# A change to a kernel

A Trainium2 kernel in raw Bass. Each change is traced through the code before it is run; then its result is given, and at the end why.

## The inputs

From the reference program:

~~~python
kernel_name = 'mk_seq_postln_d2_jaxref_r8_47fc44'
~~~

The reference program's inputs, by name, type and shape:

~~~text
L0_attn_hidden_states: float32 [4, 256, 256]
L0_attn_Wq: float32 [3072, 256]
L0_attn_Wk: float32 [3072, 256]
L0_attn_Wv: float32 [2048, 256]
L0_attn_Wo: float32 [256, 2048]
L0_ffn_W1: float32 [1024, 256]
L0_ffn_W2: float32 [256, 1024]
L0_ffn_W3: float32 [1024, 256]
L1_attn_norm1_w: float32 [256]
L1_attn_wq: float32 [256, 128]
L1_attn_wk: float32 [256, 128]
L1_attn_wv: float32 [256, 256]
L1_attn_w_ig: float32 [256, 8]
L1_attn_b_ig: float32 [8]
L1_attn_w_fg: float32 [256, 8]
L1_attn_b_fg: float32 [8]
L1_attn_w_og: float32 [256, 256]
L1_attn_mh_w: float32 [256]
L1_attn_w_out: float32 [256, 256]
L1_attn_norm2_w: float32 [256]
L1_attn_w_gate: float32 [256, 1024]
L1_attn_w_up: float32 [256, 1024]
L1_attn_w_down: float32 [1024, 256]
L1_ffn_w_gate: int8 [256, 1024]
L1_ffn_w_up: int8 [256, 1024]
L1_ffn_w_down: int8 [1024, 256]
L1_ffn_s_gate: float32 [1024]
L1_ffn_s_up: float32 [1024]
L1_ffn_s_down: float32 [256]
~~~

## The kernel

This version passes the check below. Parts that the changes do not touch are left out, as marked.

~~~python
import math
import numpy as np
import concourse.bass as bass
from concourse import mybir
from contextlib import ExitStack
F32 = mybir.dt.float32
F32R = mybir.dt.float32r
I8 = mybir.dt.int8
ACT = mybir.ActivationFunctionType
ALU = mybir.AluOpType
AX = mybir.AxisListType
P = 128
B, S, D = 4, 256, 256
TOK = B * S
KT = D // P
TT = S // P
H, DN, DR, DV = 16, 128, 64, 128
HG = 4
NG = H // HG
SLOTS = NG * B
PIECE = 512
GP = 10
RING = 5
FF = 1024
FT = FF // P
SCALE = 1.0 / math.sqrt(DN)
LN_EPS = 1e-5
def attention(nc, keep, x_tok, x_T, w_att, w_ffn0, w2_raw, rope, ident_d, had_d):
    xTh, xTl, WBh, WBl, xres, ident = (keep[k] for k in ("xTh", "xTl", "WBh", "WBl", "xres", "ident"))
    QKh, QKl = keep["QKh"], keep["QKl"]
    rope_f = keep["stage"][:, 0:4 * PIECE].rearrange("p (a n) -> p a n", n=PIECE)
    with ExitStack() as ctx:
# ... lines 33 to 36 left out
        def sem(name):
            return ctx.enter_context(nc.semaphore(name))
# ... lines 39 to 44 left out
        rot_l = sb("rot_l", [P, 2, 2, S], F32R)
# ... lines 46 to 49 left out
        raw = sb("raw", [P, RING, PIECE], F32)
        WOh, WOl = sb("WOh", [P, 2, PIECE], F32R), sb("WOl", [P, 2, PIECE], F32R)
        w2t = sb("w2t", [P, FT, D], F32)
# ... lines 53 to 65 left out
        scr_q = nc.dram_tensor("scr_q", (2, 4, 32, HG, S), F32).ap()
        scr_k = nc.dram_tensor("scr_k", (2, 4, 32, HG, S), F32).ap()
        SC = [pb(f"SC{i}", [P, TT, S]) for i in range(2)]
        PT = pb("PT", [P, TT, S])
# ... lines 70 to 76 stand in the diff
        x_hi = sem("x_hi")
        x_split = sem("x_split")
        raw_in = [sem(f"raw_in{i}") for i in range(RING)]
# ... lines 80 to 85 stand in the diff
        rope_sum = sem("rope_sum")
        rope_hi = sem("rope_hi")
# ... lines 88 to 95 stand in the diff
        exp_ready = sem("exp_ready")
        rinv_ready = sem("rinv_ready")
        probs_ready = sem("probs_ready")
# ... lines 99 to 118 left out
        def weights(i, hi):
            return (WBh if hi else WBl)[:, i, :] if i < 8 else (WOh if hi else WOl)[:, i - 8, :]
        place, spare, butterflies = list(range(FT)), FT, []
        for step in (1, 2, 4):
            for i in range(FT):
                if not i & step:
# ... lines 125 to 131 stand in the diff
        def w2_tile(i):
            return w2t[:, i, :] if i < FT else keep["stage"][:, 4 * PIECE:4 * PIECE + D]
        def w_down(hi, i):
            return (QKh if hi else QKl)[:, 0, i, :]
        def x_chunk(hi, c):
            return (xTh if hi else xTl)[:, :, c * S:(c + 1) * S]
        block = ctx.enter_context(nc.Block())
        @block.sync
        def _(sp):
            def spill(s, k, i):
                scr, spilled = ((scr_q, spill_q), (scr_k, spill_k))[i]
                for part, src, done in ((0, rot_h, rope_hi), (1, rot_l, rope_lo)):
                    sp.wait_ge(done, 2 * s + i + 1)
                    for half in range(2):
                        sp.dma_start(scr[k % 2, 2 * part + half].rearrange("p j n -> j p n"),
# ... lines 147 to 161 stand in the diff
                sp.dma_start(raw[:, i, :], w_att[0, :, i, :]).then_inc(raw_in[i], 16)
            load_x(0)
            load_first(0)
            load_first(1)
            sp.dma_start(tables[:, :, :, :], rope).then_inc(tab_in, 16)
            for i in range(2, RING):
# ... lines 168 to 170 left out
            for i in range(RING):
                sp.wait_ge(w_split, i + 1)
                sp.dma_start(raw[:, i, :], w_att[0, :, RING + i, :]).then_inc(raw_in[i], 16)
                if i == 1:
                    spill(0, 0, 0)
                if i == 3:
                    spill(0, 0, 1)
# ... lines 178 to 220 stand in the diff
                n = len(lhs)
                for i, ((ah, al), (bh, bl)) in enumerate(zip(lhs, rhs)):
                    pe.matmul(out, ah, bh, start=(i == 0), stop=False)
# ... lines 224 to 255 stand in the diff
                                 [(WBh[:, 6 + t, :], WBl[:, 6 + t, :]) for t in range(KT)])
                last.then_inc(piece_ready, 1)
# ... lines 258 to 265 stand in the diff
                for t in range(TT):
                    q, keys = slice(t * P, (t + 1) * P), slice(S, 2 * S)
                    out = bank[:, t, :]
                    pe.matmul(out, QKh[:, par, j, q], QKh[:, par, j, keys], start=True, stop=False)
                    pe.matmul(out, QKh[:, par, j, q], QKl[:, par, j, keys], start=False, stop=False)
                    pe.matmul(out, QKl[:, par, j, q], QKh[:, par, j, keys], start=False, stop=False)
                    pe.matmul(out, Q2[:, par, j, q], K2[:, par, j, :], start=False, stop=False)
                    last = pe.matmul(out, Q2[:, par, j, q], K3[:, par, j, :], start=False, stop=True)
                last.then_inc(scores_ready, 1)
# ... lines 275 to 283 left out
            def values(u, s, k, j, first):
                if j == 0:
                    pe.wait_ge(part_split, 6 * s + 6)
# ... lines 287 to 289 left out
                heads = slice(j * DV, (j + 1) * DV)
                last = three(O[:, 0:S], [(Vh[:, k % 2, t, heads], Vl[:, k % 2, t, heads]) for t in range(TT)],
                             [(PTh[:, j % 2, t, :], PTl[:, j % 2, t, :]) for t in range(TT)])
                last.then_inc(head_ready, 1)
            def output(s, k, first):
                if k % 4 == 0:
                    pe.wait_ge(w_split, GP * ((s // 4 if isinstance(s, int) else group[0]) + 1))
# ... lines 297 to 299 left out
                for t in range(TT):
                    rows = slice(t * P, (t + 1) * P)
                    last = three(OUT[:, t, :], [(OTh[:, k % 2, j, rows], OTl[:, k % 2, j, rows]) for j in range(HG)],
# ... lines 303 to 305 left out
            def tail(q):
                bank = PJ[q % 3]
                if q < 3:
                    pe.wait_ge(part_split, 6 * SLOTS)
# ... lines 310 to 317 left out
                else:
                    pe.wait_ge(x_new, q - 3)
                    for f in range(KT):
                        for t in range(TT):
                            last = pe.transpose(bank[:, f * S + t * P:f * S + (t + 1) * P],
                                                xres[:, TT * (q - 4) + t, f * P:(f + 1) * P], ident[:, :])
                last.then_inc(tail_ready, 1)
            def emit(s, k):
# ... lines 326 to 336 stand in the diff
                    if j == 3 and k > 0:
                        output(s - 1, k - 1, first=(k == 1))
                    if k > 0 or j >= 2:
                        back = (s, k) if j >= 2 else (s - 1, k - 1)
                        values(u - 2, *back, (j - 2) % 4, first=(k == 0 and j == 2))
                    if k == 15:
# ... lines 343 to 350 stand in the diff
                group[0] = g + 1
                for k in range(2, 6):
                    emit(4 * g + k, k)
            for s in (14, 15):
                emit(s, s)
            last_u = 4 * SLOTS - 1
            turn_probs(last_u, 3, False)
            values(last_u - 1, SLOTS - 1, 15, 2, False)
            values(last_u, SLOTS - 1, 15, 3, False)
            tail(6)
            output(SLOTS - 1, 15, False)
        def part_dst(k, p, hi):
            if p < 6:
                return (QKh if hi else QKl)[:, k % 2, p - 2, :]
# ... lines 365 to 372 stand in the diff
                if p < 2:
                    act.wait_ge(rope_sum, 4 * s + 2 * p + 2)
                    if k > 0:
# ... lines 376 to 382 stand in the diff
                for t in range(TT):
                    last = act.activation(probs[:, j % 2, t, :], SC[j % 2][:, t, :], ACT.Exp, scale=SCALE,
                                          bias=nmax[:, j % 2, t:t + 1], accum_out=rsum[:, j % 2, t:t + 1])
# ... lines 386 to 392 left out
            def weight_piece(i, g, free):
                act.wait_ge(*free)
                act.wait_ge(raw_in[i % RING], 32 * g + 16 * (i // RING + 1))
                act.activation(weights(i, True), raw[:, i % RING, :], ACT.Copy).then_inc(w_hi, 1)
            def tail(q):
                act.wait_ge(tail_ready, q + 1)
                if q < 4:
                    act.wait_ge(rope_lo, 2 * SLOTS)
                    act.activation(rope_f[:, q, :], PJ[q % 3][:, :], ACT.Copy)
                    act.activation(w_down(True, q), PJ[q % 3][:, :], ACT.Copy).then_inc(tail_hi, 1)
# ... lines 403 to 409 stand in the diff
                    if k > 0 or j >= 2:
                        act.wait_ge(pT_ready, u - 1)
# ... lines 412 to 428 stand in the diff
                        for q in TAIL[j]:
# ... lines 430 to 436 stand in the diff
            for what, i in START_ACT:
                if what == "x":
                    act.wait_ge(x_in[i], 16)
                    act.activation(x_chunk(True, i), x_raw[:, i, :, :], ACT.Copy).then_inc(x_hi, 1)
# ... lines 441 to 446 stand in the diff
                emit(s, s, 0)
            with act.Fori(0, NG - 1) as g:
                for k in range(2, 6):
                    emit(4 * g + k, k, g + k // 4)
            for s in (14, 15):
                emit(s, s, NG - 1)
            last_u = 4 * SLOTS - 1
            pT(last_u, 3)
            oT(last_u - 1, 15, 2)
            oT(last_u, 15, 3)
            tail(6)
        @block.vector
# ... lines 459 to 465 stand in the diff
                        dve.wait_ge(tab_in, 32)
                    bank = PJ[BANK[p]][:, :].rearrange("p (c n) -> p c n", c=2)
                    for f in range(2):
                        table = tables[:, p, f:f + 1, :].broadcast_to([P, 2, S])
                        last = dve.tensor_tensor(rope_f[:, f, :].rearrange("p (c n) -> p c n", c=2), bank, table,
                                                 ALU.mult)
                    last.then_inc(rope_prod, 1)
                else:
                    dve.wait_ge(part_hi, 6 * s + p - 1)
                    dve.tensor_tensor(part_dst(k, p, False), PJ[BANK[p]][:, :],
                                      part_dst(k, p, True).bitcast(F32), ALU.subtract).then_inc(part_split, 1)
            def row_max(u, j):
                dve.wait_ge(scores_ready, u + 1)
# ... lines 479 to 497 left out
            def accumulate(s, k):
# ... lines 499 to 503 left out
                rows = slice(TT * (k % 4), TT * (k % 4) + TT)
# ... lines 505 to 519 left out
            def split_batch(c):
                dve.wait_ge(tail_hi, 5 + c)
                dve.tensor_tensor(x_chunk(False, c), PJ[(4 + c) % 3][:, :].rearrange("p (t n) -> p t n", t=KT),
                                  x_chunk(True, c).bitcast(F32), ALU.subtract).then_inc(xt_split, 1)
            def emit(s, k):
                for j in range(HG):
# ... lines 526 to 531 stand in the diff
                    if j == ACC_STEP and k > 1:
                        accumulate(s - 2, k - 2)
                    normalise(u, j)
                    if k > 0 or j >= 1:
# ... lines 536 to 541 stand in the diff
                    if k > 0 or j >= 2:
                        oT(u - 2, k if j >= 2 else k - 1, (j - 2) % 4)
                    if k == 15:
                        if j == 0:
                            norm_stats(0)
                        for q in TAIL[j]:
                            if q >= 4:
                                split_batch(q - 4)
                        if j == 1:
                            norm_apply(0)
                            norm_stats(1)
                        if j == 2:
                            norm_apply(1)
            dve.memset(mhalf[:, :], -0.5).then_inc(mh_set, 1)
            for what, i in START_DVE:
                if what == "x":
                    dve.wait_ge(x_hi, i + 1)
                    dve.tensor_tensor(x_chunk(False, i), x_raw[:, i, :, :], x_chunk(True, i).bitcast(F32),
                                      ALU.subtract).then_inc(x_split, 1)
                elif what == "w":
# ... lines 562 to 567 stand in the diff
                emit(s, s)
            with dve.Fori(0, NG - 1) as g:
                for k in range(2, 6):
                    emit(4 * g + k, k)
            for s in (14, 15):
                emit(s, s)
            last_u = 4 * SLOTS - 1
# ... lines 575 to 583 left out
        def _(pool):
            def rotate(s, k, p):
                pool.wait_ge(rope_prod, 2 * s + p + 1)
                if k > 0:
                    pool.wait_ge(rope_lo, 2 * s + p - 1)
# ... lines 589 to 616 stand in the diff
                for i in range(12 * s, 12 * s + 12):
                    dst, a, b, op = butterflies[i]
                    if i:
                        pool.wait_ge(tiles_done, i)
                    pool.tensor_tensor(w2_tile(dst), w2_tile(a), w2_tile(b), op).then_inc(tiles_done, 1)
            with pool.Fori(0, NG - 1) as g:
                for k in range(2, 6):
                    emit(4 * g + k, k, g + (k // 4))
            for s in (14, 15):
                emit(s, s, 3)
            pool.wait_ge(mh_set, 1)
            def split_down(q):
                pool.wait_ge(tail_hi, q + 1)
                pool.tensor_tensor(w_down(False, q), rope_f[:, q, :], w_down(True, q).bitcast(F32),
# ... lines 631 to 644 left out
HM, DQ, DH = 8, 16, 32
# ... lines 646 to 653 left out
def layers(nc, keep, wl_d, wg_d, bg_d, cols_d, mask_d, wm_d, w8_d, sdown_d, out_d):
    xTh, xTl, WBh, WBl, xres, ident, stage, QKh, QKl = (
        keep[k] for k in ("xTh", "xTl", "WBh", "WBl", "xres", "ident", "stage", "QKh", "QKl"))
    with ExitStack() as ctx:
# ... lines 658 to 661 left out
        def sem(name):
            return ctx.enter_context(nc.semaphore(name))
# ... lines 664 to 667 left out
        WI = sb("WI", [P, 12, PIECE], F32R)
        gate_w = WI[:, :, :].rearrange("p a n -> p (a n)")[:, 12 * PIECE - 4 * KT * WIDE:]
        WGh, WGl = (gate_w[:, i * 2 * KT * WIDE:(i + 1) * 2 * KT * WIDE].rearrange("p (t g n) -> p t g n", t=KT, g=2)
                    for i in range(2))
        raw = sb("raw2", [P, RING, PIECE])
        raw8_words = raw[:, 0:3, :].rearrange("p a n -> p (a n)").bitcast(mybir.dt.int32)
        raw8 = raw8_words.bitcast(I8).rearrange("p (a n) -> p a n", n=PIECE)
        x1 = sb("x1", [P, B * TT, D])
# ... lines 676 to 701 left out
        wg_f = stage1[:, 0:2 * KT * WIDE].rearrange("p (t g n) -> p t g n", t=KT, g=2)
        A = [a[:, :].rearrange("p (h n) -> p h n", h=HM) for a in (stage, stage1)]
        og_v = x1[:, :, :].rearrange("p (c t) d -> p c t d", c=B)
        scr_m = nc.dram_tensor("scr_m", (B, 32, S), F32).ap()
        UG = [pb(f"UG{i}") for i in range(4)]
        OUTS = pb("OUTS", (P, 2, 512))
# ... lines 708 to 718 left out
        wm_in = [sem(f"l_wm_in{i}") for i in range(RING)]
        ffn_sems = [{n: sem(f"f{i}_{n}") for n in ("up", "silu", "gated", "f_hi", "f_lo", "down")} for i in range(3)]
        xh_v = xTh[:, :, :].rearrange("p t (c n) -> p t c n", c=B)
        xl_v = xTl[:, :, :].rearrange("p t (c n) -> p t c n", c=B)
        res_v = xres[:, :, :].rearrange("p (c t) d -> p c t d", c=B)
        x1_v = x1[:, :, :].rearrange("p (c t) d -> p c t d", c=B)
        def settle(eng, *values):
            for v in values:
                if not isinstance(v, int):
# ... lines 728 to 782 left out
        def pe_T(pe, k, c):
# ... lines 784 to 786 left out
            elif k == 3:
# ... lines 788 to 790 left out
            if not (isinstance(n, int) and n == 0):
                pe.wait_ge(s_["xt_split"], n)
            for f in range(KT):
                for t in range(TT):
                    src = xs[:, t, f * P:(f + 1) * P] if k else res_v[:, c, t, f * P:(f + 1) * P]
                    last = pe.transpose(TB[:, f * S + t * P:f * S + (t + 1) * P], src, ident[:, :])
            last.then_inc(s_["xt_ready"], 1)
        W_COL = {1: C_N1, 2: C_N2}
        def act_hi(act, k, c):
# ... lines 800 to 802 left out
            tb = TB[:, :].rearrange("p (t n) -> p t n", t=KT)
            if k in W_COL:
                for f in range(KT):
# ... lines 806 to 810 left out
        def dve_lo(dve, k, c):
            n = N_T[k] + c
            dve.wait_ge(s_["xt_hi"], n + 1)
            tb = TB[:, :].rearrange("p (t n) -> p t n", t=KT)
            if k in W_COL:
                for f in range(KT):
# ... lines 817 to 822 left out
        T_STEP = {0: 5, 1: 6, 3: 5, 4: FT}
        AFTER = {0: 1, 1: 3, 2: 4}
        BEFORE = {0: 0, 1: 2, 2: 3}
        def w_up(kind, t, ht, which, hi=True):
            piece, at = 4 * t + ht // 2, (ht % 2) * 2 * P + which * P
            src = WI if kind == 2 else WBh if hi else WBl
            return src[:, piece, at:at + P]
        def w_down(kind, ht, hi=True):
            if kind == 2:
                return WI[:, FT + ht // 2, (ht % 2) * D:(ht % 2 + 1) * D]
            return (WDh if hi else WDl)[:, ht, :]
        def chunks(eng, kind, step, hook, first_hook=None):
            def chunk(c, first):
                for ht in range(FT):
# ... lines 837 to 842 left out
            with eng.Fori(1, B) as c:
                chunk(c, False)
        def ffn_pe(pe, kind, first_hook=None):
            q = ffn_sems[kind]
            def up(c, ht, first):
                if ht == 0 and not (first and kind == 0):
                    pe.wait_ge(s_["xt_split"], 1 if kind == 0 else N_T[BEFORE[kind]] + c + 1)
                if not (first and ht < 4):
                    pe.wait_ge(q["gated"], FT * c + ht - 3)
                for which in range(2):
                    out = UG[ht % 4][:, which * S:(which + 1) * S]
                    for t in range(KT):
                        wh = w_up(kind, t, ht, which)
                        pe.matmul(out, wh, xh_v[:, t, c, :], start=(t == 0), stop=False)
                        last = pe.matmul(out, wh, xl_v[:, t, c, :], start=False, stop=(kind == 2 and t == KT - 1))
                        if kind != 2:
                            last = pe.matmul(out, w_up(kind, t, ht, which, False), xh_v[:, t, c, :],
                                             start=False, stop=(t == KT - 1))
                last.then_inc(q["up"], 1)
            def down(c, ht, first):
                if ht == 1:
                    down(c, 0, first)
                pe.wait_ge(q["f_lo"], FT * c + ht + 1)
                if ht == 0 and not (first and kind == 0):
                    if kind == 2 and not first:
                        pe.wait_ge(s_["scaled"], c)
                    elif kind == 1 and first:
# ... lines 870 to 872 left out
                for t in range(TT):
                    rows = slice(t * P, (t + 1) * P)
                    out = OUTS[:, t, 0:D]
                    pe.matmul(out, fh[:, ht, rows], w_down(kind, ht), start=(ht == 0), stop=False)
                    last = pe.matmul(out, fl[:, ht, rows], w_down(kind, ht), start=False,
                                     stop=(kind == 2 and ht == FT - 1))
                    if kind != 2:
                        last = pe.matmul(out, fh[:, ht, rows], w_down(kind, ht, False), start=False,
                                         stop=(ht == FT - 1))
                last.then_inc(q["down"], 1)
            def step(c, ht, first):
# ... lines 884 to 886 left out
                elif ht < LAG and not first:
                    down(c - 1, ht + FT - LAG, False)
# ... lines 889 to 896 left out
            for ht in range(FT - LAG, FT):
                down(B - 1, ht, False)
        def ffn_act(act, kind, first_hook=None):
            q = ffn_sems[kind]
            def silu(c, ht, first):
                act.wait_ge(q["up"], FT * c + ht + 1)
                if not (first and ht < 2):
                    act.wait_ge(q["gated"], FT * c + ht - 1)
                scale = cols[:, C_SG + ht:C_SG + ht + 1] if kind == 2 else 1.0
                act.activation(ga[:, ht % 2, 0:S], UG[ht % 4][:, 0:S], ACT.Silu, scale=scale).then_inc(q["silu"], 1)
            def hi(c, ht):
                act.wait_ge(q["gated"], FT * c + ht + 1)
                act.activation(fh[:, ht, :], gb[:, ht % 2, 0:S], ACT.Copy).then_inc(q["f_hi"], 1)
            def step(c, ht, first):
# ... lines 911 to 913 left out
                elif not first:
                    hi(c - 1, FT - 1)
# ... lines 916 to 921 left out
            hi(B - 1, FT - 1)
        def add_out(dve, kind, c):
            q = ffn_sems[kind]
            dve.wait_ge(q["down"], FT * (c + 1))
            src = OUTS[:, :, 0:D]
            if kind == 1:
                dve.wait_ge(s_["x1_mid"], B)
            if kind == 2:
                dve.wait_ge(s_["x_added"], N_ADD[4] + c)
                dve.wait_ge(s_["xt_ready"], N_T[3] + B)
                dve.tensor_tensor(xs[:, :, :], src, sdown[:, :].rearrange("p (a d) -> p a d", a=1).broadcast_to([P, TT, D]),
                                  ALU.mult).then_inc(s_["scaled"], 1)
                dve.wait_ge(s_["scaled"], c + 1)
                src = xs[:, :, :]
            dve.tensor_tensor(res_v[:, c, :, :], src, res_v[:, c, :, :], ALU.add).then_inc(s_["x_added"], 1)
        def ffn_dve(dve, kind, first_hook=None):
            q = ffn_sems[kind]
            def gate(c, ht, first):
                dve.wait_ge(q["silu"], FT * c + ht + 1)
                if not (first and ht < 2):
                    dve.wait_ge(q["f_lo"], FT * c + ht - 1)
# ... lines 943 to 948 left out
            def lo(c, ht):
                dve.wait_ge(q["f_hi"], FT * c + ht + 1)
                dve.tensor_tensor(fl[:, ht, :], gb[:, ht % 2, 0:S], fh[:, ht, :].bitcast(F32),
                                  ALU.subtract).then_inc(q["f_lo"], 1)
            def step(c, ht, first):
# ... lines 954 to 956 left out
                elif not first:
                    lo(c - 1, FT - 1)
            chunks(dve, kind, step, lambda k, c, ht: dve_hook(dve, k, c, ht), first_hook)
            lo(B - 1, FT - 1)
# ... lines 961 to 968 left out
        def mlp_place(i, hi):
            if i < FT:
                return (WBh if hi else WBl)[:, i, :]
            at = slice(2 * (i - FT), 2 * (i - FT) + 2)
            return (WDh if hi else WDl)[:, at, :].rearrange("p a d -> p (a d)")
# ... lines 974 to 985 left out
        def ffn_pool(pool, kind, extra=None):
# ... lines 987 to 993 left out
            with pool.Fori(1, B) as c:
# ... lines 995 to 999 left out
        def _(sp):
# ... lines 1001 to 1004 left out
            sp.dma_start(stage1[:, 0:2 * KT * WIDE], wg_d).then_inc(s_["wg_in"], 16)
            sp.dma_start(raw[:, :, :], wl_d).then_inc(s_["wl_in"], 16)
            for i in range(RING):
                sp.wait_ge(s_["wl_split"], i + 1)
                sp.dma_start(raw[:, i, :], wm_d[:, i, :]).then_inc(wm_in[i], 16)
            def m_rows(c):
                if c > 1:
                    sp.wait_ge(s_["e_ready"], HM * (c - 1))
                src = scr_m[c:c + 1, 0:HM, :]
                sp.dma_start(A[c % 2][:, :, 0:S], src.broadcast_to([P, HM, S])).then_inc(a_in[c % 2], 16)
                sp.dma_start(A[c % 2][:, :, S:S + P], src[:, :, P:S].broadcast_to([P, HM, P])).then_inc(a_in[c % 2], 16)
            def more(lo_, hi_):
                for i in range(lo_, hi_):
                    sp.wait_ge(s_["wm_split"], i - RING + 1)
                    sp.wait_ge(wm_in[i % RING], 16 * (i // RING))
                    sp.dma_start(raw[:, i % RING, :], wm_d[:, i, :]).then_inc(wm_in[i % RING], 16)
# ... lines 1021 to 1025 left out
            more(RING, 10)
# ... lines 1027 to 1031 left out
            with sp.Fori(0, B) as c:
# ... lines 1033 to 1036 left out
        def _(pe):
            ffn_pe(pe, 0)
            def six(out, lhs, rhs):
                for t in range(KT):
                    pe.matmul(out, lhs[t][0], rhs[t][0], start=(t == 0), stop=False)
                    pe.matmul(out, lhs[t][0], rhs[t][1], start=False, stop=False)
                    last = pe.matmul(out, lhs[t][1], rhs[t][0], start=False, stop=(t == KT - 1))
                return last
            def x_parts(c):
                return [(xh_v[:, t, c, :], xl_v[:, t, c, :]) for t in range(KT)]
            def project_gates(c):
# ... lines 1048 to 1051 left out
                w = slice(96 - 32 * c, 96 - 32 * c + P)
                for n, out in enumerate(gate_sums):
                    for i in range(3 * KT):
                        t, (a, b) = i // 3, ((WGh, xh_v), (WGh, xl_v), (WGl, xh_v))[i % 3]
                        last = pe.matmul(out, a[:, t, n, w], b[:, t, c, :], start=(c == 0 and i == 0),
                                         stop=(c == B - 1 and i == 3 * KT - 1))
                last.then_inc(s_["gates_ready"], 1)
            def project(c):
                if c == 0:
                    pe.wait_ge(s_["wl_split"], LP - 1)
                for i in range(2):
                    if c:
                        pe.wait_ge(s_["qk_split"], 2 * c - 1 + i)
                    for n in range(2):
                        w = slice((2 * i + n) * P, (2 * i + n + 1) * P)
                        last = six(UG[i][:, n * S:(n + 1) * S], [(WLh[:, t, w], WLl[:, t, w]) for t in range(KT)],
                                   x_parts(c))
                    last.then_inc(s_["qk_ready"], 1)
                for t in range(TT):
                    if c:
                        pe.wait_ge(s_["og_ready"], 2 * (c - 1) + t + 1)
                    rows = slice(t * P, (t + 1) * P)
                    six(UG[2 + t][:, :], [(xh_v[:, f, c, rows], xl_v[:, f, c, rows]) for f in range(KT)],
                        [(WLh[:, 2 + f, :], WLl[:, 2 + f, :]) for f in range(KT)]).then_inc(s_["vog_ready"], 1)
            def rows_T():
                pe.wait_ge(s_["nm_ready"], 1)
                for i, row in enumerate((gr, nm)):
                    for t in range(TT):
                        at = (2 * i + t) * P
                        last = pe.transpose(X[:, at:at + P], row[:, t * P:(t + 1) * P], ident[:, :])
                last.then_inc(s_["rows_ready"], 1)
            def scores(c, h):
                r, n = slice(32 * (h % 4), 32 * (h % 4) + 32), (h // 4) * S
# ... lines 1085 to 1089 left out
                for keys, q, out in ((n, slice(n, n + S), bank[:, 0:S]), (n + P, slice(n + P, n + S), bank[:, S:S + P])):
# ... lines 1091 to 1111 left out
            def heads_T(c):
# ... lines 1113 to 1117 left out
                for f in range(KT):
# ... lines 1119 to 1122 left out
            def project_out(c):
# ... lines 1124 to 1126 left out
                for t in range(TT):
                    rows = slice(t * P, (t + 1) * P)
                    last = six(X[:, t * D:(t + 1) * D], [(hTh[:, f, rows], hTl[:, f, rows]) for f in range(KT)],
                               [(WLh[:, 4, f * D:(f + 1) * D], WLl[:, 4, f * D:(f + 1) * D]) for f in range(KT)])
# ... lines 1131 to 1147 left out
            project(0)
# ... lines 1149 to 1152 left out
            for c in range(1, B):
                project(c)
# ... lines 1155 to 1171 left out
        def _(act):
# ... lines 1173 to 1201 left out
            def decay(c, h):
# ... lines 1203 to 1206 left out
                e, a, at = ga[:, h % 2, :], A[c % 2], 32 * c + h
                act.activation(e[:, 0:S], a[:, h, 0:S], ACT.Exp, scale=-1.0, bias=gcol[:, 0, at:at + 1])
                act.activation(e[:, S:S + P], a[:, h, S:S + P], ACT.Exp, scale=-1.0,
                               bias=gcol[:, 1, at:at + 1]).then_inc(s_["e_ready"], 1)
# ... lines 1211 to 1231 left out
            def hoT(c):
# ... lines 1233 to 1235 left out
                for f in range(KT):
# ... lines 1237 to 1239 left out
            def mlp_hi(lo_, hi_):
                for i in range(lo_, hi_):
                    act.wait_ge(wm_in[i % RING], 16 * (i // RING + 1))
                    if i == 0:
                        act.wait_ge(ffn_sems[0]["down"], FT * B)
                    act.activation(mlp_place(i, True), raw[:, i % RING, :], ACT.Copy).then_inc(s_["wm_hi"], 1)
# ... lines 1246 to 1293 left out
        def _(dve):
# ... lines 1295 to 1358 left out
            def hoT(c):
                dve.wait_ge(s_["hoT_hi"], c + 1)
                for f in range(KT):
# ... lines 1362 to 1420 left out
        def _(pool):
# ... lines 1422 to 1450 left out
            def split_mlp(lo_, hi_):
                for i in range(lo_, hi_):
                    pool.wait_ge(s_["wm_hi"], i + 1)
                    pool.tensor_tensor(mlp_place(i, False), raw[:, i % RING, :], mlp_place(i, True).bitcast(F32),
# ... lines 1455 to 1473 left out
def _layout(i):
# ... lines 1475 to 1479 left out
    w_att = np.empty((NG, P, GP, PIECE), f)
    for g in range(NG):
        rot = [W[H * DN:].reshape(H, 2, DR // 2, D)[HG * g:HG * g + HG, half].reshape(P, D)
               for W in (Wq, Wk) for half in range(2)]
        w_att[g, :, 0:2] = by_kt(np.concatenate(rot).T)
        for pair in range(2):
            h = HG * g + 2 * pair
            w_att[g, :, 2 + 2 * pair:4 + 2 * pair] = by_kt(
                np.concatenate([W[n * DN:(n + 1) * DN] for n in (h, h + 1) for W in (Wq, Wk)]).T)
        w_att[g, :, 6:8] = by_kt(Wv[g * PIECE:(g + 1) * PIECE].T)
        w_att[g, :, 8:10] = Wo[:, g * PIECE:(g + 1) * PIECE].T.reshape(2, 2, P, D).transpose(2, 0, 1, 3).reshape(P, 2, PIECE)
    def gate_up(gate, up):
        both = np.stack([gate.reshape(D, FT, P), up.reshape(D, FT, P)], 2)
        return both.reshape(KT, P, 4, PIECE).transpose(1, 0, 2, 3).reshape(P, 8, PIECE)
# ... lines 1494 to 1515 left out
    return {
        "x_tok": x, "x_T": x.T, "w_att": w_att,
        "w_ffn0": gate_up(i["L0_ffn_W1"].T, i["L0_ffn_W3"].T), "w2_raw": down(i["L0_ffn_W2"].T),
# ... lines 1519 to 1529 left out
def build(nc, out_d, x_tok, x_T, w_att, w_ffn0, w2_raw, rope, ident_d, had_d, **later):
    with ExitStack() as ctx:
        def sb(name, shape, dt):
            return ctx.enter_context(nc.sbuf_tensor(name, shape, dt))
        keep = {
            "xTh": sb("xTh", [P, KT, TOK], F32R), "xTl": sb("xTl", [P, KT, TOK], F32R),
            "WBh": sb("WBh", [P, FT, PIECE], F32R), "WBl": sb("WBl", [P, FT, PIECE], F32R),
# ... lines 1537 to 1540 left out
        attention(nc, keep, x_tok, x_T, w_att, w_ffn0, w2_raw, rope, ident_d, had_d)
# ... lines 1542 to 1553 left out
~~~

## The check

Each version is built for the chip and then run in the instruction-level simulator with its race detector on. The run must end, and the outputs must be finite and agree with the reference within bounds. A version can fail by a data race, a semaphore race, a deadlock, NaN or inf, wrong values, a read of memory that it has not written, or a refusal by the build. The simulator fills memory that was never written with NaN and refuses most reads of bytes that still belong to an earlier tile. The race detector takes semaphore waits and drains, with what follows from them, as order. Queue order serves between TensorE's matmuls and transposes, except in the row-tile case below; on another engine it does not order a compute instruction's write after an earlier compute instruction's read, whatever the distance. It also counts as data races, when nothing orders them, two engines on one PSUM bank and 32-partition quadrant, reads included; two matmuls from different row tiles of one tiling mode into one bank and quadrant; and two Pool instructions in which different Q7 cores both read or both write the same 16 partitions, the cores being counted from each operand's start partition. A wait on an engine's compute instruction covers its earlier compute instructions. Most reads of SBUF or PSUM bytes last written under another tensor's name are refused, padding included.

## Change 1, to the kernel above

~~~diff
--- before.py
+++ after.py
@@ -70,7 +70,7 @@
         O = pb("O", [P, 2 * S])
         PJ = [pb(f"PJ{i}", [P, 2 * S]) for i in range(3)]
         OUT = pb("OUT", [P, TT, D])
-        BANK = [0, 1, 2, 0, 1, 2, 0, 1]
+        BANK = [1, 2, 0, 1, 2, 0, 0, 1]
         x_in = [sem(f"x_in{b}") for b in range(B)]
         tab_in = sem("tab_in")
         res_in = sem("res_in")
@@ -80,6 +80,7 @@
         w_hi = sem("w_hi")
         w_split = sem("w_split")
         piece_ready = sem("piece_ready")
+        rope_ready = sem("rope_ready")
         part_hi = sem("part_hi")
         part_split = sem("part_split")
         rope_prod = sem("rope_prod")
@@ -88,8 +89,8 @@
         rope_lo = sem("rope_lo")
         spill_q = sem("spill_q")
         spill_k = sem("spill_k")
-        stack_q = sem("stack_q")
-        stack_k = sem("stack_k")
+        stack_q = [sem(f"stack_q{i}") for i in range(2)]
+        stack_k = [sem(f"stack_k{i}") for i in range(2)]
         scores_ready = sem("scores_ready")
         rmax_ready = sem("rmax_ready")
         nmax_ready = sem("nmax_ready")
@@ -125,7 +126,8 @@
                     a, b = place[i], place[i + step]
                     butterflies += [(spare, a, b, ALU.add), (b, a, b, ALU.subtract)]
                     place[i], spare = spare, a
-        ORDER = [([0, 1], [2]), ([3], [4]), ([5], [6]), ([7], [])]
+        ORDER = [([2], [3]), ([4], [5]), ([], []), ([6], [7])]
+        ROPE_STEP = 2
         EARLY_MAX = (0, 1, 2)
         ACC_STEP = 1
         TAIL = [(0, 1), (2,), (3, 4), (5,)]
@@ -147,15 +149,16 @@
                                      src[:, i, half, :].bitcast(F32)).then_inc(spilled, 16)
             def fill(s, k):
                 par = k % 2
-                sp.wait_ge(piece_ready, 8 * s + 2)
+                if k > 1:
+                    sp.wait_ge(scores_ready, 4 * (s - 1))
                 sp.wait_ge(spill_q, 64 * (s + 1))
                 sp.dma_start(Q2[:, par, :, :].bitcast(F32),
-                             scr_q[par].rearrange("r p j n -> (r p) j n")).then_inc(stack_q, 16)
+                             scr_q[par].rearrange("r p j n -> (r p) j n")).then_inc(stack_q[par], 16)
                 sp.wait_ge(spill_k, 64 * (s + 1))
                 for dst, r in ((K2, 0), (K3, 2)):
                     for half in range(2):
                         sp.dma_start(dst[64 * half:64 * half + 64, par, :, :].bitcast(F32),
-                                     scr_k[par, r:r + 2].rearrange("r p j n -> (r p) j n")).then_inc(stack_k, 16)
+                                     scr_k[par, r:r + 2].rearrange("r p j n -> (r p) j n")).then_inc(stack_k[par], 16)
             def load_x(b):
                 sp.dma_start(x_raw[:, b, :, :], x_T.rearrange("(t p) (b n) -> b p t n", p=P, b=B)[b]).then_inc(x_in[b], 16)
             def load_first(i):
@@ -178,43 +181,40 @@
             fill(0, 0)
             load_x(2)
             load_x(3)
+            spill(1, 1, 0)
+            spill(1, 1, 1)
+            fill(1, 1)
             sp.dma_start(had, had_d).then_inc(w2_in, 16)
             sp.dma_start(xres[:, :, :], x_tok.rearrange("(t p) d -> p t d", p=P)).then_inc(res_in, 16)
-            def emit(s, k):
-                group_end = k % 4 == 2
-                last_group = k == 14
+            def emit(s, k, g):
+                last_group = k == 13 or k == 14
+                pieces = FT if last_group else GP
                 def load(i):
-                    src = w_ffn0[:, i, :] if last_group else w_att_next(i)
+                    src = w_ffn0[:, i, :] if last_group else w_att[g + 1, :, i, :]
                     sp.dma_start(raw[:, i % RING, :], src).then_inc(raw_in[i % RING], 16)
-                def w_att_next(i):
-                    return w_att[turn[0] + 1, :, i, :]
-                pieces = FT if last_group else GP
-                if group_end:
+                if k % 4 == 1:
                     for i in range(RING):
-                        sp.wait_ge(w_split, GP * (turn[0] + 1) - RING + i + 1)
+                        sp.wait_ge(w_split, GP * (g + 1) - RING + i + 1)
                         sp.wait_ge(raw_in[i], 32)
                         load(i)
-                if k < 15:
-                    spill(s + 1, k + 1, 0)
-                    spill(s + 1, k + 1, 1)
-                    fill(s + 1, k + 1)
-                if group_end:
+                if k % 4 == 2:
                     for i in range(RING, pieces):
-                        sp.wait_ge(w_split, GP * (turn[0] + 1) + i - RING + 1)
+                        sp.wait_ge(w_split, GP * (g + 1) + i - RING + 1)
                         sp.wait_ge(raw_in[i % RING], 48)
                         load(i)
+                if k < 14:
+                    spill(s + 2, k + 2, 0)
+                    spill(s + 2, k + 2, 1)
+                    fill(s + 2, k + 2)
             sp.wait_ge(x_split, B)
             sp.dma_start(w2t[:, :, :].rearrange("p (a b) d -> p a (b d)", b=2), w2_raw).then_inc(w2_in, 16)
-            turn = [0]
             for s in (0, 1):
-                emit(s, s)
-            with sp.Fori(0, NG - 1) as g:
-                turn[0] = g
+                emit(s, s, 0)
+            with sp.Fori(0, NG - 2) as g:
                 for k in range(2, 6):
-                    emit(4 * g + k, k)
-            turn[0] = NG - 1
-            for s in (14, 15):
-                emit(s, s)
+                    emit(4 * g + k, k, g + k // 4)
+            for s in range(10, SLOTS):
+                emit(s, s, s // 4)
         @block.tensor
         def _(pe):
             def three(out, lhs, rhs):
@@ -224,32 +224,51 @@
                     pe.matmul(out, ah, bl, start=False, stop=False)
                     last = pe.matmul(out, al, bh, start=False, stop=(i == n - 1))
                 return last
+            def project(out, p, toks):
+                for c in range(2):
+                    w = slice((2 * (p % 2) + c) * P, (2 * (p % 2) + c + 1) * P)
+                    at = 2 * (p // 2)
+                    last = three(out[:, c * S:(c + 1) * S], [(WBh[:, at + t, w], WBl[:, at + t, w]) for t in range(KT)],
+                                 [(xTh[:, t, toks], xTl[:, t, toks]) for t in range(KT)])
+                return last
+            def rope_piece(s, k, p):
+                b = k % 4
+                if p == 0:
+                    pe.wait_ge(x_split, b + 1)
+                    if b == 0:
+                        pe.wait_ge(w_split, GP * (s // 4 if isinstance(s, int) else group[0]) + 2)
+                if k == 1 and p == 0:
+                    pe.wait_ge(part_split, 6)
+                elif k:
+                    pe.wait_ge(part_split, 6 * (s - 1) + 2 + p)
+                project(PJ[BANK[p]], p, slice(b * S, b * S + S)).then_inc(rope_ready, 1)
+            def bank_free(s, k, p):
+                if p == 2 and k:
+                    pe.wait_ge(part_split, 6 * s - 1)
+                if p == 3:
+                    if k < 2:
+                        pe.wait_ge(rope_prod, 2 * s + 1)
+                    else:
+                        pe.wait_ge(part_split, 6 * s)
+                if p == 4:
+                    pe.wait_ge(rope_prod, 2 * s + 2)
+                if p == 5:
+                    pe.wait_ge(part_split, 6 * s + 1)
+                if p == 6:
+                    pe.wait_ge(part_split, 6 * s + 4)
+                if p == 7:
+                    if k in (0, 15):
+                        pe.wait_ge(part_split, 6 * s + 2)
+                    else:
+                        pe.wait_ge(rope_prod, 2 * s + 3)
             def piece(s, k, p):
                 b = k % 4
                 out = PJ[BANK[p]]
-                toks = slice(b * S, b * S + S)
-                if p == 0:
-                    pe.wait_ge(x_split, b + 1)
-                if k and p < 3:
-                    pe.wait_ge(part_split, 6 * s - [1, 0, 2][p])
-                if p in (3, 4):
-                    pe.wait_ge(rope_prod, 2 * s + p - 2)
-                if p > 4:
-                    pe.wait_ge(part_split, 6 * s + p - 4)
+                bank_free(s, k, p)
                 if b == 0 and p % 2 == 0:
                     pe.wait_ge(w_split, GP * (s // 4 if isinstance(s, int) else group[0]) + 2 + p)
-                if p < 2:
-                    for c in range(2):
-                        w = slice((2 * p + c) * P, (2 * p + c + 1) * P)
-                        last = three(out[:, c * S:(c + 1) * S], [(WBh[:, t, w], WBl[:, t, w]) for t in range(KT)],
-                                     [(xTh[:, t, toks], xTl[:, t, toks]) for t in range(KT)])
-                elif p < 6:
-                    j = p - 2
-                    for c in range(2):
-                        w = slice((2 * (j % 2) + c) * P, (2 * (j % 2) + c + 1) * P)
-                        at = 2 + 2 * (j // 2)
-                        last = three(out[:, c * S:(c + 1) * S], [(WBh[:, at + t, w], WBl[:, at + t, w]) for t in range(KT)],
-                                     [(xTh[:, t, toks], xTl[:, t, toks]) for t in range(KT)])
+                if p < 6:
+                    last = project(out, p, slice(b * S, b * S + S))
                 else:
                     rows = slice(b * S + (p - 6) * P, b * S + (p - 5) * P)
                     last = three(out[:, :], [(xTh[:, t, rows], xTl[:, t, rows]) for t in range(KT)],
@@ -258,8 +277,8 @@
             def scores(s, k, j):
                 u, par, bank = 4 * s + j, k % 2, SC[j % 2]
                 if j == 0:
-                    pe.wait_ge(stack_q, 16 * (s + 1))
-                    pe.wait_ge(stack_k, 64 * (s + 1))
+                    pe.wait_ge(stack_q[par], 8 * (s - par) + 16)
+                    pe.wait_ge(stack_k[par], 32 * (s - par) + 64)
                 pe.wait_ge(part_split, 6 * s + j + 1)
                 if k > 0 or j >= 2:
                     pe.wait_ge(exp_ready, u - 1)
@@ -326,11 +345,15 @@
                 for j in range(HG):
                     u = 4 * s + j
                     scores(s, k, j)
+                    if j == ROPE_STEP and k < 14:
+                        rope_piece(s + 2, k + 2, 0)
                     if k < 15:
                         for p in ORDER[j][0]:
                             piece(s + 1, k + 1, p)
                     if k > 0 or j >= 1:
                         turn_probs(u - 1, (j - 1) % 4, first=(k == 0 and j == 1))
+                    if j == ROPE_STEP and k < 14:
+                        rope_piece(s + 2, k + 2, 1)
                     if k < 15:
                         for p in ORDER[j][1]:
                             piece(s + 1, k + 1, p)
@@ -343,8 +366,12 @@
                         for q in TAIL[j]:
                             tail(q)
             group = [0]
-            for p in range(8):
+            for p in range(2):
+                rope_piece(0, 0, p)
+            for p in range(2, 8):
                 piece(0, 0, p)
+            for p in range(2):
+                rope_piece(1, 1, p)
             for s in (0, 1):
                 emit(s, s)
             with pe.Fori(0, NG - 1) as g:
@@ -365,8 +392,8 @@
             return (Vh if hi else Vl)[:, k % 2, p - 6, :]
         def plan(text):
             return [(word[0], int(word[1:])) for word in text.split()]
-        START_ACT = plan("x0 w0 w1 w2 w3 p0 w4 p2 w5 p1 w6 p3 w7 p4 p5 p6 x1 p7 w8 w9 x2 x3")
-        START_DVE = plan("x0 w0 w1 p0 w2 w3 p1 w4 p2 w5 w6 p3 w7 p4 p5 p6 x1 p7 w8 w9 x2 x3")
+        START_ACT = plan("x0 w0 w1 w2 w3 p0 w4 p2 w5 p1 w6 p3 w7 p4 p5 p6 x1 p7 r0 r1 w8 w9 x2 x3")
+        START_DVE = plan("x0 w0 w1 p0 w2 w3 p1 w4 p2 w5 w6 p3 w7 p4 p5 p6 x1 p7 r0 r1 w8 w9 x2 x3")
         @block.scalar
         def _(act):
             def part(s, k, p):
@@ -376,7 +403,7 @@
                         act.wait_ge(spill_k if p else spill_q, 64 * s)
                     act.activation(rot_h[:, p, :, :], rope_f[:, 2 + p, :], ACT.Copy).then_inc(rope_hi, 1)
                 else:
-                    act.wait_ge(piece_ready, 8 * s + p + 1)
+                    act.wait_ge(piece_ready, 6 * s + p - 1)
                     act.activation(part_dst(k, p, True), PJ[BANK[p]][:, :], ACT.Copy).then_inc(part_hi, 1)
             def exps(u, j):
                 act.wait_ge(nmax_ready, u + 1)
@@ -403,7 +430,7 @@
                 else:
                     act.activation(x_chunk(True, q - 4), PJ[q % 3][:, :].rearrange("p (t n) -> p t n", t=KT),
                                    ACT.Copy).then_inc(tail_hi, 1)
-            REPLACED = [(), (0, 1), (2, 3), (4, 5, 6, 7)]
+            REPLACED = [(0, 1), (2, 3), (4, 5), (6, 7)]
             def emit(s, k, g):
                 for j in range(HG):
                     u = 4 * s + j
@@ -412,17 +439,16 @@
                     exps(u, j)
                     if k < 15:
                         for p in ORDER[j][0]:
-                            if p >= 2:
-                                part(s + 1, k + 1, p)
+                            part(s + 1, k + 1, p)
+                    if j == ROPE_STEP + 1 and k < 14:
+                        part(s + 2, k + 2, 0)
                     if k > 0 or j >= 1:
                         pT(u - 1, (j - 1) % 4)
                     if k < 15:
-                        if j == 0:
-                            part(s + 1, k + 1, 0)
-                        if j == 1:
-                            part(s + 1, k + 1, 1)
                         for p in ORDER[j][1]:
                             part(s + 1, k + 1, p)
+                    if j == ROPE_STEP + 1 and k < 14:
+                        part(s + 2, k + 2, 1)
                     if k > 0 or j >= 2:
                         oT(u - 2, k if j >= 2 else k - 1, (j - 2) % 4)
                     if k == 15:
@@ -430,7 +456,10 @@
                             tail(q)
                     if k % 4 == 2:
                         for i in REPLACED[j]:
-                            weight_piece(i, g + 1, (piece_ready, 8 * (s + 1) + i - i % 2 + 2))
+                            if i < 2:
+                                weight_piece(i, g + 1, (rope_ready, 2 * (s + 1) + 2))
+                            else:
+                                weight_piece(i, g + 1, (piece_ready, 6 * (s + 1) + i - i % 2))
                     if k == 5 and j == 0:
                         for i in (8, 9):
                             weight_piece(i, g, (out_ready, s - 1))
@@ -441,6 +470,8 @@
                 elif what == "w":
                     act.wait_ge(raw_in[i % RING], 16 * (i // RING + 1))
                     act.activation(weights(i, True), raw[:, i % RING, :], ACT.Copy).then_inc(w_hi, 1)
+                elif what == "r":
+                    part(1, 1, i)
                 else:
                     part(0, 0, i)
             for s in (0, 1):
@@ -459,7 +490,7 @@
         def _(dve):
             def part(s, k, p):
                 if p < 2:
-                    dve.wait_ge(piece_ready, 8 * s + p + 1)
+                    dve.wait_ge(rope_ready, 2 * s + p + 1)
                     if k > 0 or p:
                         dve.wait_ge(rope_sum, 4 * s + 2 * p)
                     else:
@@ -526,6 +557,8 @@
                     u = 4 * s + j
                     if not (j and j - 1 in EARLY_MAX):
                         row_max(u, j)
+                    if j == ROPE_STEP and k < 14:
+                        part(s + 2, k + 2, 0)
                     if k < 15:
                         for p in ORDER[j][0]:
                             part(s + 1, k + 1, p)
@@ -536,6 +569,8 @@
                         pT(u - 1, (j - 1) % 4)
                     if j in EARLY_MAX:
                         row_max(u + 1, j + 1)
+                    if j == ROPE_STEP and k < 14:
+                        part(s + 2, k + 2, 1)
                     if k < 15:
                         for p in ORDER[j][1]:
                             part(s + 1, k + 1, p)
@@ -562,6 +597,8 @@
                     dve.wait_ge(w_hi, i + 1)
                     dve.tensor_tensor(weights(i, False), raw[:, i % RING, :], weights(i, True).bitcast(F32),
                                       ALU.subtract).then_inc(w_split, 1)
+                elif what == "r":
+                    part(1, 1, i)
                 else:
                     part(0, 0, i)
             for s in (0, 1):
@@ -589,28 +626,43 @@
                 c, sn, y = rope_f[:, 0, :], rope_f[:, 1, :], rope_f[:, 2 + p, :]
                 pool.tensor_tensor(y[:, 0:S], c[:, 0:S], sn[:, S:2 * S], ALU.subtract).then_inc(rope_sum, 1)
                 pool.tensor_tensor(y[:, S:2 * S], c[:, S:2 * S], sn[:, 0:S], ALU.add).then_inc(rope_sum, 1)
+            def split_rope(s, k, p):
                 pool.wait_ge(rope_hi, 2 * s + p + 1)
                 pool.wait_ge(rope_sum, 4 * s + 2 * p + 2)
                 if k > 0:
                     pool.wait_ge(spill_k if p else spill_q, 64 * s)
-                pool.tensor_tensor(rot_l[:, p, :, :], y.rearrange("p (c n) -> p c n", c=2),
+                pool.tensor_tensor(rot_l[:, p, :, :], rope_f[:, 2 + p, :].rearrange("p (c n) -> p c n", c=2),
                                    rot_h[:, p, :, :].bitcast(F32), ALU.subtract).then_inc(rope_lo, 1)
             def split_piece(n, i):
                 pool.wait_ge(w_hi, n + 1)
                 pool.tensor_tensor(weights(i, False), raw[:, i % RING, :], weights(i, True).bitcast(F32),
                                    ALU.subtract).then_inc(w_split, 1)
             def emit(s, k, g):
-                if k < 15:
-                    rotate(s + 1, k + 1, 0)
-                    rotate(s + 1, k + 1, 1)
-                if k % 4 == 2:
-                    for i in range(8):
-                        split_piece(GP * (g + 1) + i, i)
                 if k == 5:
                     for i in (8, 9):
                         split_piece(GP * g + i, i)
-            rotate(0, 0, 0)
-            rotate(0, 0, 1)
+                if k % 4 == 2:
+                    for i in range(4):
+                        split_piece(GP * (g + 1) + i, i)
+                if k < 14:
+                    for p in range(2):
+                        rotate(s + 2, k + 2, p)
+                if k % 4 == 2:
+                    for i in (4, 5):
+                        split_piece(GP * (g + 1) + i, i)
+                if k < 14:
+                    for p in range(2):
+                        split_rope(s + 2, k + 2, p)
+                if k % 4 == 2:
+                    for i in (6, 7):
+                        split_piece(GP * (g + 1) + i, i)
+            for p in range(2):
+                rotate(0, 0, p)
+                split_rope(0, 0, p)
+            for p in range(2):
+                rotate(1, 1, p)
+            for p in range(2):
+                split_rope(1, 1, p)
             pool.wait_ge(w2_in, 32)
             for s in (0, 1):
                 emit(s, s, 0)
~~~

### Trace

1. Hunks in order.
- BANK becomes [1,2,0,1,2,0,0,1], which re-banks PJ.
- `rope_ready` is new, and `stack_q`/`stack_k` become pairs.
- ORDER is now 2,3 / 4,5 / none / 6,7, and `ROPE_STEP = 2`.
- `fill` swaps its wait and uses the paired semaphores. SP gains spill/fill of slot 1, runs two slots ahead, and its raw loads move.
- PE gains `project`, `rope_piece` and `bank_free`, and the `scores` waits change.
- ACT and DVE get r0/r1, part(s+2) calls, and new thresholds in `part` and `weight_piece`.
- Pool's `rotate` is split into `rotate` and `split_rope`, and its emit order changes.

2. PSUM banks, steady state. In emit(s) PE issues p2(s+1) bank 0, p3 bank 1, p4 bank 2, p5 bank 0, rope0(s+2) bank 1, rope1(s+2) bank 2, p6(s+1) bank 0, p7 bank 1. Does each wait cover the previous occupant's reader? With t=s+1, part_split counts p2..p7 as 6t+1..6t+6.
- p2(t) follows p6(t-1): `6 * s - 1` = 6(t-1)+5, which is p6.
- p3(t) follows p7(t-1): 6t.
- p4(t) follows rope1(t): `rope_prod, 2 * s + 2`.
- p5 follows p2: 6t+1.
- rope0(t+1) follows p3(t): `6 * (s - 1) + 2 + p` = 6t+2. rope1(t+1) follows p4(t): 6t+3.
- p6 follows p5: 6t+4.
- p7 follows rope0(t+1): 2t+3.
All are exact. ACT's read of a bank precedes DVE's through part_hi, and rope banks are read by DVE alone.

3. Bank edges.
- Slot 0: p3 follows rope0 (rope_prod 1), p4 follows rope1 (2), and p7 follows p3 with `k in (0, 15)`, part_split 2.
- rope0(1) follows p7(0): part_split 6. rope1(1) follows p4(0): 3.
- p3(1) follows rope0(1): k<2, rope_prod 3. p2(1) follows p6(0): 5.
- Slot 15: there is no rope0(16), so p7 follows p3(15): part_split 92.
- Slot 14, reached in the loop as k=6, waits rope_prod 31, which is rope0(15), issued in emit(13).
Tail banks wait part_split 96, after every piece. No bank stays exposed.

4. Counters. piece_ready now rises 6 per slot (p2..p7). ACT's `6 * s + p - 1` gives 1 for p2(0) and 6 for p7(0). rope_ready is 2 per slot, and DVE's `2 * s + p + 1` matches. The part order on ACT and DVE is 2,3,4,5,6,7, so `part_hi >= 6 * s + p - 1` still names the right piece.

5. Weight replacement. `at = 2 * (p // 2)` reads weights 0,1 for ropes, 2,3 for p2/p3, 4,5 for p4/p5; p6/p7 use 6,7. In emit(4g+2) ACT overwrites 0,1 after `rope_ready, 2 * (s + 1) + 2`, both ropes of slot 4g+3, the old group's last. Pieces 2,3 wait 6(s+1)+2, 4,5 wait +4, and 6,7 wait +6. The next rope (slot 4g+4) waits w_split GP*(g+1)+2 with group[0]=g+1. At k=14 the rope wait is 32, exactly the final count. Old readers are covered.

6. SP raw loads. `sp.Fori(0, NG - 2)` runs g=0,1 (slots 2..9), then 10..15 are unrolled.
- k=1, g=0 loads w_att[1] pieces 0..4 after w_split 6..10.
- k=5 with g+1 loads w_att[g+2], at most w_att[3].
- k=10 loads pieces 5..9 of w_att[3] after w_split 31..35.
- k=13, g=3 loads w_ffn0 0..4 after w_split 36..40, and k=14 loads 5..7 after 41..43.
Each raw slot is reloaded only after Pool (or DVE at start) split it. ACT's read is before that through w_hi. The raw_in counts (32 per group) meet ACT's thresholds.

7. Does `spill(s+2)` overwrite scr[par] while fill(s) still reads it? The first spill write waits rope_hi 2(s+2)+1. ACT raises that at j=3 of emit(s), after `exps(u, j)`, which waits nmax_ready, hence row_max, hence scores(s,3), and PE waited on stack_q[par] and stack_k[par] of slot s first. That chain of waits orders the DRAM reuse.

8. Fill targets. Q2/K2/K3[par] were last read by scores(s-2). `scores_ready, 4 * (s - 1)` is the end of slot s-2. Stack waits: slot 0: 16/64; slot 1: 16/64; slot 6: 64/256; slot 15: 128/512. Each parity has (s-par)/2+1 fills at 16 and 64, so they are equal. The next fill on a parity is issued after PE passed the earlier wait, so no increments from two fills mix. The Trainium skill warns that two DMAs in flight on one semaphore can satisfy an intermediate count; the per-parity pair and full counts avoid it here.

9. Rope buffers.
- DVE writes rope_f[0:2] after `rope_sum >= 4s+2p`, so Pool has read the previous products.
- Pool writes y after `rope_lo >= 2s+p-1`, the same p of slot s-1; split_rope had waited rope_hi, so ACT's read is finished too.
- split_rope itself waits rope_sum 4s+2p+2 for y, then spill_q/spill_k 64*s for rot_l.
- ACT writes rot_h after the same spill count. Those spills of rot_l had waited rope_lo, which also covers Pool's read of rot_h.
Two rotates before two splits keep rope_sum's numbering.

10. QK and V destinations. ACT p2(s+1) at j=0 follows exps(4s), hence scores(s,0), which PE issues after slot s-1's scores. p6/p7 at j=3 reuse slot s-1's V half, last read by values(4s-1) in emit(s) j=1; ACT's oT(u-2) of j=1 has turned that head. DVE's low halves follow part_hi. Both are ordered.

11. Start-up cycle? DVE reaches r0 after p7; PE rope0(1) needs part_split 6 and x_split 2, both earlier in START_DVE. Pool rotate(1,1,0) needs rope_prod 3 and rope_lo 1. ACT r0 needs rope_sum 6 and spill_q 64, which SP issued before load 7. SP issues load_x(2) and load_x(3) before spill(1), so x2/x3 arrive, and w8/w9 were loaded already. fill(1,1) has no scores wait. PE's rope0(2) waits x_split 3, from START. No cycle appears.

12. Steady cycle at k%4==2, the densest case. ACT writes 0,1 at the end of j=0 and 2,3 at j=1, so Pool passes four splits. PE rope0(s+2) at j=2 needs part p3, given by DVE at j=0, plus w_split. DVE part 0, Pool rotate 0, then DVE part 1 after row_max(j=3). That row_max needs PE scores(3), before which rope1 needs only p4, done at DVE j=1. ACT j=3 waits rope_sum after rotate. Pool pieces 4,5 need ACT j=2 only. SP's load(9) needs piece 4 and then goes on to the spill, whose split_rope needs spill of slot s+1, issued in SP emit(s-1). At k=5 Pool's 8,9 need ACT j=0 with out_ready s-1, the output issued in emit(s-1). Everything points backwards.

13. Stack use runs forward also: scores(s+1,0) needs fill(s+1), which needs spill from ACT/Pool emit(s-1) and scores_ready 4s, all older. Left-out lines (pT, oT, tail details) are untouched by the diff and not judged.

14. Weighing: no count disagrees, and no buffer is left with an uncovered reader. The riskiest new access is the two-ahead spill into scr[par], closed by `act.wait_ge(nmax_ready, u + 1)` ahead of part(s+2,0); next is rope0 on bank 1 between p3 and p7, closed by `6 * (s - 1) + 2 + p` and `rope_prod, 2 * s + 3`. The forecast is a pass, with the remaining risk in unseen lines.

Verdict before the run: it passes the check (chance of passing: 87 in 100).

### Result

The version passed the check. It also gave the right result on a Trainium2 chip.

## Why change 1 passed

A near version failed with a semaphore race:

~~~text
SemaphoreRace: SP (I-105) increments semaphore 125:stack_q from 16 to 32 and is not ordered after PE (I-653)'s wait for it >= 16, which can be met by SP (I-84) (incremented it to 16) and also by this update: on hardware the wait may pass after either.
~~~

From that version to this one:

~~~diff
--- before.py
+++ after.py
@@ -90,6 +90,6 @@
         spill_q = sem("spill_q")
         spill_k = sem("spill_k")
-        stack_q = sem("stack_q")
-        stack_k = sem("stack_k")
+        stack_q = [sem(f"stack_q{i}") for i in range(2)]
+        stack_k = [sem(f"stack_k{i}") for i in range(2)]
         scores_ready = sem("scores_ready")
         rmax_ready = sem("rmax_ready")
@@ -154,10 +154,10 @@
                 sp.wait_ge(spill_q, 64 * (s + 1))
                 sp.dma_start(Q2[:, par, :, :].bitcast(F32),
-                             scr_q[par].rearrange("r p j n -> (r p) j n")).then_inc(stack_q, 16)
+                             scr_q[par].rearrange("r p j n -> (r p) j n")).then_inc(stack_q[par], 16)
                 sp.wait_ge(spill_k, 64 * (s + 1))
                 for dst, r in ((K2, 0), (K3, 2)):
                     for half in range(2):
                         sp.dma_start(dst[64 * half:64 * half + 64, par, :, :].bitcast(F32),
-                                     scr_k[par, r:r + 2].rearrange("r p j n -> (r p) j n")).then_inc(stack_k, 16)
+                                     scr_k[par, r:r + 2].rearrange("r p j n -> (r p) j n")).then_inc(stack_k[par], 16)
             def load_x(b):
                 sp.dma_start(x_raw[:, b, :, :], x_T.rearrange("(t p) (b n) -> b p t n", p=P, b=B)[b]).then_inc(x_in[b], 16)
@@ -198,8 +198,4 @@
                         sp.wait_ge(raw_in[i], 32)
                         load(i)
-                if k < 14:
-                    spill(s + 2, k + 2, 0)
-                    spill(s + 2, k + 2, 1)
-                    fill(s + 2, k + 2)
                 if k % 4 == 2:
                     for i in range(RING, pieces):
@@ -207,4 +203,8 @@
                         sp.wait_ge(raw_in[i % RING], 48)
                         load(i)
+                if k < 14:
+                    spill(s + 2, k + 2, 0)
+                    spill(s + 2, k + 2, 1)
+                    fill(s + 2, k + 2)
             sp.wait_ge(x_split, B)
             sp.dma_start(w2t[:, :, :].rearrange("p (a b) d -> p a (b d)", b=2), w2_raw).then_inc(w2_in, 16)
@@ -278,6 +278,6 @@
                 u, par, bank = 4 * s + j, k % 2, SC[j % 2]
                 if j == 0:
-                    pe.wait_ge(stack_q, 16 * (s + 1))
-                    pe.wait_ge(stack_k, 64 * (s + 1))
+                    pe.wait_ge(stack_q[par], 8 * (s - par) + 16)
+                    pe.wait_ge(stack_k[par], 32 * (s - par) + 64)
                 pe.wait_ge(part_split, 6 * s + j + 1)
                 if k > 0 or j >= 2:
~~~

The easiest place to break was the fill that now runs ahead. `fill(1, 1)` stands before the slot loop and skips its `scores_ready` wait because of `if k > 1:`. Nothing orders its DMAs after PE's stack wait for slot 0, and no wait orders them after the DMAs of `fill(0, 0)` that this wait counts.

The near version shows the result. With one `stack_q`, SP (I-105) takes it from 16 to 32 unordered after PE (I-653)'s wait for 16. I-84 is likely the Q2 DMA of `fill(0, 0)`, and I-105 that of `fill(1, 1)`. The rule is the message's: an increment that could also meet an earlier wait must be ordered after that wait, or after the increments that the wait counted. The DMA page of the Trainium skill gives the chip's reason: two DMAs in flight on one semaphore can satisfy a count before the first has landed.

Here `then_inc(stack_q[par], 16)` gives the slots separate semaphores. The next increment on semaphore 0 is slot 2's. Its fill waits `scores_ready, 4 * (s - 1)`, which is 4, and that counts slot 0's scores, issued after PE's stack wait. The thresholds follow: `8 * (s - par) + 16` is 128 at slot 15 after eight fills of 16, and `32 * (s - par) + 64` is 512 after eight of 64.

In the kernel before the change, `sp.wait_ge(piece_ready, 8 * s + 2)` held a fill back: for slot 1 it needs a piece that PE issues after `scores(0, 0, 0)`.

The trace in hindsight. The forecast was right. Step 8 decided it: per-parity semaphores, full counts, and a next fill on a parity only after PE passed the earlier wait. Step 11 noted that `fill(1,1)` has no scores wait but used this only against a cycle; it did not add that nothing orders its DMAs after PE's stack wait for slot 0 or after the DMAs of `fill(0, 0)`, which is why a shared semaphore would race. Step 10 leaned on `oT`, whose body is left out, for the V halves. The result settles that doubt and the cycles of steps 11 and 12 for this build, and the chip run gave the right result.

To carry over. When a DMA producer is moved a slot further ahead, check that the next increment of its completion semaphore is ordered after the consumer's wait for the earlier one, or after the increments that this wait counts; if neither, give each slot in flight its own semaphore and recompute the thresholds.
